# A change to a kernel

A Trainium2 kernel in raw Bass. Each change is traced through the code before it is run; then its result is given, and at the end why.

## The inputs

From the reference program:

~~~python
kernel_name = 'mk_xattn_seq_d1_seqx_r2_f32fa6'
~~~

The reference program's inputs, by name, type and shape:

~~~text
x: float32 [2, 2048, 640]
ctx_768: float32 [2, 128, 384]
L0_xattn_Wq: float32 [640, 640]
L0_xattn_Wk: float32 [384, 640]
L0_xattn_Wv: float32 [384, 640]
L0_xattn_Wq_ca: float32 [4, 640]
L0_xattn_Wk_ca: float32 [384, 640]
L0_xattn_Wv_ca: float32 [384, 640]
L0_xattn_Wout: float32 [640, 640]
L0_xattn_b_out: float32 [640]
~~~

## The kernel

This version passes the check below. Parts that the changes do not touch are left out, as marked.

~~~python
import numpy as np
import concourse.bass as bass
from concourse import mybir
from contextlib import ExitStack
F32, F32R = mybir.dt.float32, mybir.dt.float32r
ALU, ACT, AX = mybir.AluOpType, mybir.ActivationFunctionType, mybir.AxisListType
P = 128
B, S, H = 2, 2048, 640
NH, D = 8, 80
CAD = 384
NT = 4
NK = P - NT
SCALE = float(D) ** -0.5
TILES = S // P
KT = H // P
CT = CAD // P
SETS, R = 2, 4
BANK = 512
SLOTS = 32
HALF = H // 2
GROUPS = TILES // 2
G2 = 2 * P
YW = (NT - 1) * NH
YC = 2 * YW + 1
CW = 2 * NK + NH * NT
STRIDE = 1096
MMW = KT * STRIDE
QUADS = SETS * TILES
EW = R * CAD
E_BUFS, HI_BUFS, LO_BUFS = 3, 3, 2
UNITS = 2 * CT
UNITS_B = TILES * UNITS
V_BANK = (6, 2, 6)
OWN = 2
EARLY = 5
HERE = 3
LEFT = ({0: (0, 1), 1: (1,)}, {1: (2, 3), 2: (3,)})
RIGHT = ({2: (4,), 3: (4, 5)}, {3: (6,), 4: (6, 7)})
def head_pieces():
    return [[(h, max(h * D, j * P) - j * P, min((h + 1) * D, (j + 1) * P) - j * P) for h in range(NH)
             if h * D < (j + 1) * P and (h + 1) * D > j * P] for j in range(KT)]
def head_strips(pieces):
    before = [max([h * D - j * P for j in range(KT) for p in pieces[j] if p[0] == h] + [0]) for h in range(NH)]
    after = [max(P - D - (h * D - j * P) for j in range(KT) for p in pieces[j] if p[0] == h) for h in range(NH)]
    at = [before[0]]
    for h in range(1, NH):
        at.append(at[-1] + D + max(after[h - 1], before[h]))
    return at, at[-1] + D + max(after[NH - 1], 0)
def gather_pairs():
    index = np.linspace(0, CAD - 1, S).astype(np.int64)
    assert (index == (np.arange(S) * (CAD - 1)) // (S - 1)).all()
    return [(i, c) for i in range(TILES)
            for c in range(index[i * P] // P, index[i * P + P - 1] // P + 1)]
def y_left(k, j):
    return LEFT[k].get(j, ())
def y_right(k, j):
    return RIGHT[k].get(j, ())
def mm_at(j, k):
    if k == 0:
        return j * STRIDE, CW
    width = [3 * NK + YW * (len(y_left(a, j)) + len(y_right(a, j))) for a in range(2)]
    return j * STRIDE + CW + (width[0] if k == 2 else 0), width[k - 1]
def ps_at(j, k):
    return 0 if k == 0 else YW * (2 - len(y_left(k - 1, j)))
def s_at(j, h):
    k = 1 + h // 3 if h < 6 else 0
    at = mm_at(j, k)[0] + (YW * len(y_left(k - 1, j)) if k else 0)
    return at + (h % 3 if k else h - 6) * NK
def build(nc, x, ctx_in, wq, wk, wv, wqca, wkca, wvca, wout, bout, out):
# ... lines 70 to 76 left out
    with ctx:
        def sb(name, shape, dt=F32):
            return ctx.enter_context(nc.sbuf_tensor(name, shape, dt))
        def sem(name):
            return ctx.enter_context(nc.semaphore(name))
# ... lines 82 to 86 left out
        with nc.sbuf_tensor("wv_in", [P, 2, CT, H], F32) as wv_in:
            pass
        wo_hi = sb("wo_hi", [P, KT, H], F32R)
        with nc.sbuf_tensor("wo_in", [P, KT, H], F32) as wo_in:
            pass
        wo_lo = sb("wo_lo", [P, KT, H], F32R)
        v_tok = sb("v_tok", [P, B, H])
        vs_hi = sb("vs_hi", [P, strip_w], F32R)
        vs_lo = sb("vs_lo", [P, strip_w], F32R)
        with nc.sbuf_tensor("e_hi", [P, HI_BUFS, EW], F32R) as e_hi, nc.sbuf_tensor("vcab", [NH * NT, H], F32) as vcab:
            pass
        mm_hi = sb("mm_hi", [P, MMW], F32R)
        with (nc.sbuf_tensor("e_lo", [P, LO_BUFS, EW], F32R) as e_lo, nc.sbuf_tensor("e2nd", [P, EW], F32) as e2nd,
              nc.sbuf_tensor("ns0", [P, 2, CAD], F32) as ns0):
            pass
        mm_lo = sb("mm_lo", [P, MMW], F32R)
        xin = sb("xin", [P, 2, H])
        with nc.sbuf_tensor("kT", [P, NH, B * P], F32) as kT:
# ... lines 105 to 127 left out
        with (nc.sbuf_tensor("ctx_tok", [P, B, CAD], F32) as ctx_tok, nc.sbuf_tensor("ctxT", [P, CT, B, P], F32) as ctxT):
            pass
        with (nc.sbuf_tensor("ns1", [P, 2, CAD], F32) as ns1, nc.sbuf_tensor("p2T", [NH * NT, G2], F32) as p2T,
              nc.sbuf_tensor("e01", [P, 2, EW], F32) as e01):
            pass
        aTm = sb("aTm", [P, R, CAD], F32R)
        with (nc.sbuf_tensor("xT_used", [P, H], F32), nc.sbuf_tensor("tmp", [P, YW, NH, 2], F32) as tmp,
              nc.sbuf_tensor("tmp_rest", [P, H - 2 * NH * YW + H], F32), nc.sbuf_tensor("bias", [P, H], F32) as bias):
# ... lines 136 to 138 left out
        with nc.sbuf_tensor("wqT", [P, NH, H], F32) as wqT:
            with nc.sbuf_tensor("raw1", [P, KT * SETS, R, P], F32) as raw1:
                pass
            with (nc.sbuf_tensor("wk_in", [P, 2, CT, H], F32) as wk_in,
                  nc.sbuf_tensor("wq_in", [P, KT, H], F32) as wq_in, nc.sbuf_tensor("wqca_in", [NT, H], F32) as wqca_in,
                  nc.sbuf_tensor("v_ca", [B * NT, H], F32) as v_ca):
                pass
        with (nc.sbuf_tensor("pT_hi", [P, NH, G2], F32R) as pT_hi, nc.sbuf_tensor("pT_lo", [P, NH, G2], F32R) as pT_lo,
              nc.sbuf_tensor("oT_hi", [P, KT, G2], F32R) as oT_hi, nc.sbuf_tensor("oT_lo", [P, KT, G2], F32R) as oT_lo,
              nc.sbuf_tensor("res", [P, 2, H], F32) as res):
            pass
        gT = sb("gT", [P, SETS, S], F32R)
        ybuf = sb("ybuf", [P, TILES, 3 * NH // 2, YC], F32R)
        aTs = sb("aTs", [P, SETS, R, CAD], F32R)
        PS = ctx.enter_context(nc.psum_tensor("PS", [P, 8, BANK], F32))
        def flat(first, banks=2):
            return PS[:, first:first + banks, :].rearrange("p b n -> p (b n)")
        def slot(T, k):
            return (3 * T + k) % 4
        def s_ps(T, h):
            k = 1 + h // 3 if h < 6 else 0
            at = (2 * YW + h % 3 * NK) if k else (h - 6) * NK
            return PS[:, slot(T, k), at:at + NK]
        def g_ps(T):
            return PS[:, slot(T, 0), 2 * NK:CW].rearrange("p (h t) -> p h t", h=NH)
        def y_ps(T, k):
            at = slot(T, k) * BANK
            w = 2 * YW + 3 * NK
            return PS[:, :, :].rearrange("p b n -> p (b n)")[:, at:at + 2 * w].rearrange("p (a n) -> p a n", a=2)[:, :, 0:2 * YW]\
                .rearrange("p a (h d) -> p a h d", h=2)
        def y_to(i, k, lo):
            at = lo * (YW + 1)
            return ybuf[:, i].rearrange("p (a q t) d -> p q a t d", a=2, t=3)[:, k - 1, :, 1:3, at:at + YW]
        def y_of(i, h):
            m = h // 2
            rows = ybuf[:, i].rearrange("p k d -> p (k d)")
            return rows[:, (3 * m + 2) * YC:(3 * m + 3) * YC] if h % 2 else rows[:, 3 * m * YC:(3 * m + 2) * YC]
        def y_cols(h):
            return YC if h % 2 else 2 * YC
        def e_of(p):
            return e2nd[:, :] if p % E_BUFS == 2 else e01[:, p % E_BUFS, :]
        def sT_bank(p):
            return 3 * (p % 2)
        def mm_two(half, j, h):
            at, step = s_at(j, h), s_at(j, h + 1) - s_at(j, h)
            return half[:, at:at + 2 * step].rearrange("p (r k) -> p r k", r=2)[:, :, 0:NK]
        def mm_heads(half, j, k):
            at = s_at(j, (6, 0, 3)[k])
            n = 2 if k == 0 else 3
            return half[:, at:at + n * NK].rearrange("p (h k) -> p h k", h=n)
        def mm_g(half):
            return half[:, :].rearrange("p (j n) -> p j n", j=KT)[:, :, 2 * NK:CW]
        def y_runs(j):
            runs = []
            for k in range(2):
                at, w = mm_at(j, k + 1)
                if y_left(k, j):
                    runs.append((at, y_left(k, j)))
                if y_right(k, j):
                    runs.append((at + w - YW * len(y_right(k, j)), y_right(k, j)))
            return runs
        YRUNS = [(j, at, hs) for j in range(KT) for at, hs in y_runs(j)]
        def strip(half, j, h):
            at = strip_at[h] - (h * D - j * P)
            return half[:, at:at + P]
        def pT_ps_of(i):
            return flat((0, 2)[i]) if i < OWN else flat(4)
        def pT_rows(i):
            return NK if i < OWN else P
        def oT_bank(g, j):
            return (4, 0, 1, 6, 7)[j] if g == 0 else 6 + j % 2
        def out_bank(i):
            return 2 * (1 - i) if i < OWN else 2 * (i % 2)
        def ns_of(s):
            return (ns0, ns1)[s]
        raw_kept = nc.dram_tensor("raw_kept", (P, KT * NH, P), F32, kind="Internal").ap()
        ex_kept = nc.dram_tensor("ex_kept", (B, TILES, P, NH * P), F32, kind="Internal").ap()
# ... lines 216 to 229 left out
        sc_ps, neg_made, exp_made, yh_made, yl_made = sem("sc_ps"), sem("neg_made"), sem("exp_made"), sem("yh_made"), sem("yl_made")
# ... lines 231 to 236 left out
        aT_ps, aTa_made, aTd_made = sem("aT_ps"), sem("aTa_made"), sem("aTd_made")
        sT_ps, e_made, eha_made, ehd_made, elo_made, pv_done = (sem("sT_ps"), sem("e_made"), sem("eha_made"), sem("ehd_made"),
                                                                sem("elo_made"), sem("pv_done"))
        acc_done = sem("acc_done")
        nsa_made, nsd_made, nT_ps, rl_made, tmp_made, s2_made = (sem("nsa_made"), sem("nsd_made"), sem("nT_ps"), sem("rl_made"),
                                                                 sem("tmp_made"), sem("s2_made"))
        m2_made, s2d_made, e2_made, l2_made, r2_made, p2_made = (sem("m2_made"), sem("s2d_made"), sem("e2_made"), sem("l2_made"),
# ... lines 244 to 249 left out
        out_ps, xbias, res_made = sem("out_ps"), sem("xbias"), sem("res_made")
# ... lines 251 to 255 left out
        def _(sp):
            def load_x(b, i):
                sp.dma_start(xin[:, i % 2, :], x_rows[b * S + i * P:b * S + (i + 1) * P, :]).then_inc(x_in[i % 2], 16)
# ... lines 259 to 276 left out
            for b in range(B):
                for i in range(TILES):
                    T = b * TILES + i
# ... lines 280 to 292 left out
                def load_ex(i):
                    sp.dma_start(ex[:, i % 2].rearrange("p h k -> p (h k)"), ex_kept[b, i]).then_inc(ex_in[i % 2], 16)
# ... lines 295 to 300 left out
                for h in range(NH):
                    sp.dma_start(vcab[h * NT:(h + 1) * NT, h * D:(h + 1) * D], v_tok[NK:P, b, h * D:(h + 1) * D]).then_inc(vcab_in, 16)
                sp.wait_ge(pT_ps, b * TILES + 1)
                load_ex(2)
                sp.wait_ge(pv_done, (b + 1) * QUADS)
                sp.dma_start(bias[:, :], bout.partition_broadcast(P)).then_inc(bias_in, 16)
                sp.wait_ge(pT_ps, b * TILES + 2)
                load_ex(3)
                for i in range(TILES):
                    T = b * TILES + i
                    if i + 4 < TILES:
                        sp.wait_ge(pT_ps, T + 3)
                        load_ex(i + 4)
                    sp.wait_ge(res_made, T + 1)
                    sp.dma_start(out_rows[T * P:(T + 1) * P, :], res[:, i % 2, :]).then_inc(stored[i % 2], 16)
                    if i + 2 < TILES:
# ... lines 317 to 329 left out
        def _(pool):
# ... lines 331 to 355 left out
            def ones(shape, axes):
                view = one[:, 0:1]
                for a in range(axes):
                    view = view.unsqueeze(2)
                return view.broadcast_to(shape)
            def g_columns(b):
                nc.gpsimd.tensor_tensor(mm_g(mm_hi), wca[:, :, :, :].rearrange("p j h t -> p j (h t)"), ones([P, KT, NH * NT], 1),
                                        ALU.mult).then_inc(mmgh_made, 1)
                pool.wait_ge(mmgh_made, b + 1)
                nc.gpsimd.tensor_tensor(mm_g(mm_lo), wca[:, :, :, :].rearrange("p j h t -> p j (h t)"), mm_g(mm_hi).bitcast(F32),
                                        ALU.subtract).then_inc(mmy_made, 1)
# ... lines 367 to 383 left out
            def value_strips(b):
                for h in range(NH):
                    nc.gpsimd.tensor_tensor(vs_hi[:, strip_at[h]:strip_at[h] + D], v_tok[:, b, h * D:(h + 1) * D], ones([P, D], 0), ALU.mult)\
                        .then_inc(vsh_made, 1)
                for h in range(NH):
                    pool.wait_ge(vsh_made, b * NH + h + 1)
                    nc.gpsimd.tensor_tensor(vs_lo[:, strip_at[h]:strip_at[h] + D], v_tok[:, b, h * D:(h + 1) * D],
                                            vs_hi[:, strip_at[h]:strip_at[h] + D].bitcast(F32), ALU.subtract).then_inc(vsl_made, 1)
            def normalise(b, i):
                T = b * TILES + i
                pool.wait_ge(rinv_made, T + 1)
                nc.gpsimd.tensor_tensor(ex[:, i % 2, :, 0:NK], ex[:, i % 2, :, 0:NK],
                                        rinv[:, i % 2, :].unsqueeze(2).broadcast_to([P, NH, NK]), ALU.mult).then_inc(norm_made, 1)
# ... lines 397 to 412 left out
            for b in range(B):
# ... lines 414 to 435 left out
                def gathered(i):
                    T = b * TILES + i
                    pool.wait_ge(ex_in[i % 2], (b * GROUPS + i // 2 + 1) * 16)
                    pool.wait_ge(p2x_made, 2 * b + (1 if i < EARLY else 2))
                    nc.gpsimd.tensor_tensor(ex[:, i % 2, :, NK:P], p2x[:, i, :].rearrange("p (h t) -> p h t", h=NH), ones([P, NH, NT], 1),
                                            ALU.mult).then_inc(px_made, 1)
                def add_bias(i):
                    T = b * TILES + i
                    pool.wait_ge(x_in[i % 2], (b * TILES + GROUPS + i // 2 + 1) * 16)
                    nc.gpsimd.tensor_tensor(xin[:, i % 2, :], xin[:, i % 2, :], bias[:, :], ALU.add).then_inc(xbias, 1)
# ... lines 446 to 457 left out
        def _(act):
# ... lines 459 to 467 left out
            for b in range(B):
                def xT(i):
                    T = b * TILES + i
                    act.wait_ge(xT_ps, T + 1)
                    if i >= 2:
                        act.wait_ge(sc_ps, 3 * (T - 1))
                    nc.scalar.activation(xT_hi[:, i % 2].rearrange("p k n -> p (k n)"), flat(4)[:, 0:H], ACT.Copy).then_inc(xTh_made, 1)
                def exps(i, k):
                    T = b * TILES + i
# ... lines 477 to 492 left out
                def g(i):
                    T = b * TILES + i
                    act.wait_ge(gT_ps, T + 1)
                    nc.scalar.activation(gT[:, :, i * P:(i + 1) * P], PS[:, 5, P:P + SETS * P].rearrange("p (s n) -> p s n", s=SETS),
                                         ACT.Copy).then_inc(gT_made, 1)
                xT(0)
                if b:
                    for u in range(2):
                        act.wait_ge(stored[u], b * GROUPS * 16)
                xT(1)
                exps(0, 0)
                g(0)
                exps(0, 1)
                act.wait_ge(aTm_ps, b + 1)
                act.wait_ge(aTm_zero, b + 1)
                for r in range(R):
                    nc.scalar.activation(aTm[r * SLOTS:r * SLOTS + 16, r, :], PS[r * SLOTS:r * SLOTS + 16, 6, 0:CAD],
# ... lines 510 to 517 left out
                exps(TILES - 1, 2)
                act.wait_ge(aT_ps, 2 * b + 1)
                act.wait_ge(aTs_zero, 1)
                for r in (0, 2):
                    nc.scalar.activation(aTs[r * SLOTS:r * SLOTS + 18, 0, r, :], PS[r * SLOTS:r * SLOTS + 18, 6, 0:CAD], ACT.Copy)\
                        .then_inc(aTa_made, 1)
                def quad_exps(p):
                    N = b * QUADS + p
                    act.wait_ge(sT_ps, N + 1)
                    if p >= E_BUFS:
                        act.wait_ge(elo_made, N - E_BUFS + 1)
                    nc.scalar.activation(e_of(p), flat(sT_bank(p), 3), ACT.Exp, scale=SCALE).then_inc(e_made, 1)
                    if p % 2 == 0:
                        if p >= HI_BUFS:
                            act.wait_ge(pv_done, N - HI_BUFS + 1)
                        nc.scalar.activation(e_hi[:, p % HI_BUFS, :], flat(sT_bank(p), 3), ACT.Exp, scale=SCALE).then_inc(eha_made, 1)
                def take(s):
                    act.wait_ge(acc_done, b * SETS + s + 1)
                    nc.scalar.activation(ns_of(s)[0:2 * YC, 0, :], PS[0:2 * YC, 6, 0:CAD], ACT.Copy).then_inc(nsa_made, 1)
                for p in range(QUADS):
                    quad_exps(p)
                    if p == QUADS // 2 + 1:
                        take(0)
                def pT(i):
                    T, n = b * TILES + i, pT_rows(i)
                    act.wait_ge(pT_ps, T + 1)
                    if i >= 2:
                        act.wait_ge(oT_ps, (b * GROUPS + i // 2) * KT)
                    nc.scalar.activation(pT_hi[0:n, :, i % 2 * P:(i % 2 + 1) * P], pT_ps_of(i)[0:n].rearrange("p (h n) -> p h n", h=NH),
                                         ACT.Copy).then_inc(pTh_made, 1)
                def take_p2T():
                    act.wait_ge(p2x_ps, 2 * b + 1)
                    nc.scalar.activation(p2T[:, :], PS[0:NH * NT, 5, 0:G2], ACT.Copy).then_inc(p2T_made, 1)
                def take_p2x(n):
                    i0, i1, bank, at = ((OWN, EARLY, 5, G2), (EARLY, TILES, 7, 0))[n]
                    act.wait_ge(p2x_ps, 2 * b + n + 1)
                    nc.scalar.activation(p2x[:, i0:i1].rearrange("p i n -> p (i n)"), PS[:, bank, at:at + (i1 - i0) * 32], ACT.Copy)\
                        .then_inc(p2x_made, 1)
# ... lines 556 to 558 left out
                def oT(g):
                    if g:
                        act.wait_ge(out_ps, b * TILES + 2 * g)
                    for j in range(KT):
                        act.wait_ge(oT_ps, (b * GROUPS + g) * KT + j + 1)
                        nc.scalar.activation(oT_hi[:, j, :], PS[:, oT_bank(g, j), 0:G2], ACT.Copy).then_inc(oTh_made, 1)
                def soft2(n):
                    act.wait_ge(s2d_made, 2 * b + n + 1)
                    g0, g1 = ((0, NH), (NH, CT * NH))[n]
                    nc.scalar.activation(e2[:, g0:g1, :], e2[:, g0:g1, :], ACT.Exp, scale=-1.0).then_inc(e2_made, 1)
                def next_high(n):
                    j, k = n // 3, n % 3
                    nc.scalar.activation(mm_heads(mm_hi, j, k), mm_heads(mm_lo, j, k).bitcast(F32), ACT.Copy).then_inc(mmh_made, 1)
# ... lines 572 to 589 left out
        def _(dve):
# ... lines 591 to 615 left out
            for b in range(B):
                def xT(i):
                    T = b * TILES + i
                    dve.wait_ge(xTh_made, T + 1)
                    nc.vector.tensor_tensor(xT_lo[:, i % 2].rearrange("p k n -> p (k n)"), flat(4)[:, 0:H],
                                            xT_hi[:, i % 2].bitcast(F32).rearrange("p k n -> p (k n)"), ALU.subtract).then_inc(xTl_made, 1)
                def least(i, k):
                    T = b * TILES + i
                    dve.wait_ge(sc_ps, 3 * T + k + 1)
                    h0, h1 = ((6, 8), (0, 3), (3, 6))[k]
                    at = 2 * YW if k else 0
                    nc.vector.tensor_reduce(neg[:, i % 2, h0:h1], PS[:, slot(T, k), at:at + (h1 - h0) * NK].rearrange("p (h k) -> p h k", h=h1 - h0),
                                            AX.X, ALU.min).then_inc(neg_made, 1)
                def g_rep(T):
                    return g_ps(T).unsqueeze(2).broadcast_to([P, NH, 2, NT])
                def gs_half(i, lo):
                    return gs[:, i % 2, :, 8 * lo:8 * lo + 8].rearrange("p h (a t) -> p h a t", a=2)
                def g(i):
                    T = b * TILES + i
                    if T >= 2:
                        dve.wait_ge(gT_ps, T - 1)
                    nc.vector.tensor_copy(gs_half(i, 0).bitcast(F32R), g_rep(T)).then_inc(gsh_made, 1)
                    dve.wait_ge(gsh_made, T + 1)
                    nc.vector.tensor_tensor(gs_half(i, 1).bitcast(F32R), g_rep(T), gs_half(i, 0), ALU.subtract).then_inc(gs_made, 1)
                def y_low(i, k):
                    T = b * TILES + i
                    dve.wait_ge(exp_made, 3 * T + k + 1)
                    nc.vector.tensor_tensor(y_to(i, k, 1), y_ps(T, k), y_to(i, k, 0).bitcast(F32), ALU.subtract).then_inc(yl_made, 1)
                def inv(i):
                    T = b * TILES + i
                    dve.wait_ge(exp_made, 3 * T + 3)
                    if T >= 2:
                        dve.wait_ge(norm_made, T - 1)
                    nc.vector.reciprocal(rinv[:, i % 2, :], sums[:, i % 2, :]).then_inc(rinv_made, 1)
                def unit(i, n):
                    N = b * UNITS_B + i * UNITS + n
                    dve.wait_ge(mx_ps, N + 1)
                    nc.vector.tensor_reduce(mpart[:, n // 2, :, 2 * (n % 2):2 * (n % 2) + 2, i].rearrange("p s k -> p k s"),
                                            PS[:, 6 + N % 2, :].rearrange("p (k s n) -> p k s n", k=2, s=SETS), AX.X, ALU.max)\
                        .then_inc(mx_made, 1)
# ... lines 656 to 671 left out
                def as_half(c, lo):
                    return as_[:, c, :, 0:16].rearrange("p h (a l t) -> p h a l t", a=2, l=2)[:, :, :, lo, :]
                def ca(c):
                    return caT[:, c, b, :].unsqueeze(1).unsqueeze(1).broadcast_to([P, NH, 2, NT])
# ... lines 676 to 709 left out
                def as_max(t):
                    return as_[:, :, :, t].rearrange("p c h -> p (c h)")
# ... lines 712 to 718 left out
                for n, (s, r) in enumerate(((0, 1), (0, 3), (1, 0), (1, 1), (1, 2), (1, 3))):
                    if n % 2 == 0:
                        dve.wait_ge(aT_ps, 2 * b + s + 1)
                    nc.vector.tensor_copy(aTs[r * SLOTS:r * SLOTS + 18, s, r, :], PS[r * SLOTS:r * SLOTS + 18, 6 + s, 0:CAD]).then_inc(aTd_made, 1)
                inv(TILES - 1)
                def take(s):
                    dve.wait_ge(pv_done, b * QUADS + (s + 1) * TILES)
                    nc.vector.tensor_copy(ns_of(s)[0:2 * YC, 1, :], PS[0:2 * YC, 7, 0:CAD]).then_inc(nsd_made, 1)
                for p in range(QUADS):
                    N = b * QUADS + p
                    if p % 2:
                        dve.wait_ge(e_made, N + 1)
                        if p >= HI_BUFS:
                            dve.wait_ge(pv_done, N - HI_BUFS + 1)
                        nc.vector.tensor_copy(e_hi[:, p % HI_BUFS, :], e_of(p)).then_inc(ehd_made, 1)
                        dve.wait_ge(ehd_made, b * QUADS // 2 + p // 2 + 1)
                    else:
                        dve.wait_ge(eha_made, b * QUADS // 2 + p // 2 + 1)
                    if p >= LO_BUFS:
                        dve.wait_ge(pv_done, N - LO_BUFS + 1)
                    nc.vector.tensor_tensor(e_lo[:, p % LO_BUFS, :], e_of(p), e_hi[:, p % HI_BUFS, :].bitcast(F32), ALU.subtract)\
                        .then_inc(elo_made, 1)
                    if p == QUADS // 2:
                        take(0)
                take(1)
                def heads_sum(c):
                    ps = PS[:, 5 + c, 0:NH * YC].rearrange("p (h d) -> p h d", h=NH)
                    dve.wait_ge(nT_ps, CT * b + c + 1)
                    nc.vector.reciprocal(rl[:, c, :], ps[:, :, YW]).then_inc(rl_made, 1)
                    dve.wait_ge(rl_made, CT * b + c + 1)
                    for half in range(2):
                        last = nc.vector.tensor_tensor(tmp[:, :, :, half].rearrange("p d h -> p h d"), ps[:, :, half * (YW + 1):half * (YW + 1) + YW],
                                                       rl[:, c, :].unsqueeze(2).broadcast_to([P, NH, YW]), ALU.mult)
                    last.then_inc(tmp_made, 1)
                    dve.wait_ge(tmp_made, CT * b + c + 1)
                    nc.vector.tensor_reduce(s2[:, c * NH:(c + 1) * NH, 1:NT],
                                            tmp[:, :, :, :].rearrange("p (q t) h a -> p q t (h a)", t=NT - 1), AX.X, ALU.add).then_inc(s2_made, 1)
                def soft2(n):
                    g0, g1 = ((0, NH), (NH, CT * NH))[n]
                    dve.wait_ge(s2_made, CT * b + (1, CT)[n])
                    nc.vector.tensor_reduce(m2[:, g0:g1], s2[:, g0:g1, :], AX.X, ALU.min).then_inc(m2_made, 1)
                    dve.wait_ge(m2_made, 2 * b + n + 1)
                    nc.vector.tensor_tensor(e2[:, g0:g1, :], s2[:, g0:g1, :], m2[:, g0:g1].unsqueeze(2).broadcast_to([P, g1 - g0, NT]), ALU.subtract)\
                        .then_inc(s2d_made, 1)
                def probs2(n):
                    g0, g1 = ((0, NH), (NH, CT * NH))[n]
                    dve.wait_ge(e2_made, 2 * b + n + 1)
                    nc.vector.tensor_reduce(l2[:, g0:g1], e2[:, g0:g1, :], AX.X, ALU.add).then_inc(l2_made, 1)
                    dve.wait_ge(l2_made, 2 * b + n + 1)
                    nc.vector.reciprocal(r2[:, g0:g1], l2[:, g0:g1]).then_inc(r2_made, 1)
                    dve.wait_ge(r2_made, 2 * b + n + 1)
                    nc.vector.tensor_tensor(p2[:, :, :].rearrange("p c (h t) -> p (c h) t", t=NT)[:, g0:g1, :], e2[:, g0:g1, :],
                                            r2[:, g0:g1].unsqueeze(2).broadcast_to([P, g1 - g0, NT]), ALU.mult).then_inc(p2_made, 1)
                def pT(i):
                    T, n = b * TILES + i, pT_rows(i)
                    dve.wait_ge(pTh_made, T + 1)
                    nc.vector.tensor_tensor(pT_lo[0:n, :, i % 2 * P:(i % 2 + 1) * P], pT_ps_of(i)[0:n].rearrange("p (h n) -> p h n", h=NH),
                                            pT_hi[0:n, :, i % 2 * P:(i % 2 + 1) * P].bitcast(F32), ALU.subtract).then_inc(pTl_made, 1)
                def oT(g):
                    for j in range(KT):
                        dve.wait_ge(oTh_made, (b * GROUPS + g) * KT + j + 1)
                        nc.vector.tensor_tensor(oT_lo[:, j, :], PS[:, oT_bank(g, j), 0:G2], oT_hi[:, j, :].bitcast(F32), ALU.subtract)\
                            .then_inc(oTl_made, 1)
                def add_x(i):
                    T, u = b * TILES + i, i % 2
                    dve.wait_ge(out_ps, T + 1)
                    dve.wait_ge(xbias, T + 1)
                    if T >= 2:
                        dve.wait_ge(stored[u], (b * GROUPS + i // 2) * 16)
                    nc.vector.tensor_tensor(res[:, u, :].rearrange("p (f n) -> p f n", f=2), PS[:, out_bank(i):out_bank(i) + 2, 0:HALF],
                                            xin[:, u, :].rearrange("p (f n) -> p f n", f=2), ALU.add).then_inc(res_made, 1)
                def next_low(n):
                    j, k = n // 3, n % 3
                    dve.wait_ge(mmh_made, 4 * KT + n + 1)
                    nc.vector.tensor_tensor(mm_heads(mm_lo, j, k), mm_heads(mm_lo, j, k).bitcast(F32), mm_heads(mm_hi, j, k).bitcast(F32), ALU.subtract)\
                        .then_inc(mml_made, 1)
# ... lines 795 to 818 left out
        def _(pe):
# ... lines 820 to 864 left out
            for b in range(B):
                def xT(i):
                    T = b * TILES + i
                    pe.wait_ge(x_in[i % 2], (b * TILES + i // 2 + 1) * 16)
                    if i >= 2:
                        pe.wait_ge(gT_made, T - 1)
                    if i >= 1:
                        pe.wait_ge(xTl_made, T)
                    for j in range(KT):
                        last = nc.tensor.transpose(flat(4)[:, j * P:(j + 1) * P], xin[:, i % 2, j * P:(j + 1) * P], ident[:, :])
                    last.then_inc(xT_ps, 1)
                def g_stack(i):
                    T = b * TILES + i
                    if i + 1 < TILES:
                        pe.wait_ge(xTl_made, T + 2)
                    pe.wait_ge(gs_made, T + 1)
                    for s in range(SETS):
                        last = nc.tensor.transpose(PS[:, 5, P + s * P:P + (s + 1) * P],
                                                   gs[:, i % 2, s * R:(s + 1) * R, :].rearrange("p r n -> p (r n)"), ident[:, :])
                    last.then_inc(gT_ps, 1)
                def unit(i, n):
                    N = b * UNITS_B + i * UNITS + n
                    if n == 0:
                        pe.wait_ge(gT_made, b * TILES + i + 1)
                    if N >= 2:
                        pe.wait_ge(mx_made, N - 1)
                    c, r0 = n // 2, 2 * (n % 2)
                    for k in range(2):
                        last = mul(PS[:, 6 + N % 2, k * G2:(k + 1) * G2].rearrange("p (s n) -> p s n", s=SETS), aTm[:, r0 + k, c * P:(c + 1) * P],
                                   gT[:, :, i * P:(i + 1) * P], start=True, stop=True)
                    last.then_inc(mx_ps, 1)
                AT = (3, 12, 21, 35, 39, 43)
                def step(i):
                    T = b * TILES + i
# ... lines 899 to 968 left out
                                                   as_[:, c, s * R:(s + 1) * R, :].rearrange("p r n -> p (r n)"), ident[:, :])
                    last.then_inc(aT_ps, 1)
                def sT(p):
                    N = b * QUADS + p
                    s, kt = p // TILES, p % TILES
                    if p == 0:
                        pe.wait_ge(exp_made, 3 * (b + 1) * TILES - 2)
                        pe.wait_ge(yl_made, 2 * (b + 1) * TILES - 1)
                    elif p == 1:
                        pe.wait_ge(yl_made, 2 * (b + 1) * TILES)
                    elif p % 2 == 0:
                        pe.wait_ge(eha_made, b * QUADS // 2 + p // 2)
                    else:
                        pe.wait_ge(e_made, N - 1)
                    for r in range(R):
                        if p == 0 and r % 2:
                            pe.wait_ge(aTd_made, 6 * b + r // 2 + 1)
                        elif p == 0:
                            pe.wait_ge(aTa_made, 2 * b + r // 2 + 1)
                        if p == TILES:
                            pe.wait_ge(aTd_made, 6 * b + 3 + r)
                        at = r * CAD
                        while at < (r + 1) * CAD:
                            to = min((r + 1) * CAD, (at // BANK + 1) * BANK)
                            last = mul(flat(sT_bank(p), 3)[:, at:to], gT[:, s, kt * P:(kt + 1) * P], aTs[:, s, r, at - r * CAD:to - r * CAD],
                                       start=True, stop=True, skip_group_check=True)
                            at = to
                    last.then_inc(sT_ps, 1)
                def pv(p):
                    N = b * QUADS + p
                    s, kt = p // TILES, p % TILES
                    if p == 0:
                        pe.wait_ge(z_made, b + 1)
                        pe.wait_ge(aTa_made, 2 * (b + 1))
                        pe.wait_ge(aTd_made, 6 * (b + 1))
                        pe.wait_ge(mx_made, (b + 1) * UNITS_B)
                    if p % 2:
                        pe.wait_ge(ehd_made, b * QUADS // 2 + p // 2 + 1)
                    else:
                        pe.wait_ge(eha_made, b * QUADS // 2 + p // 2 + 1)
                    for r in range(R):
                        if kt == 0 and s == 1 and r == 0:
                            pe.wait_ge(nsa_made, SETS * b + 1)
                        if kt == 0 and s == 1 and r == 2:
                            pe.wait_ge(nsd_made, SETS * b + 1)
                        mul(PS[0:y_cols(r), 6 + r // 2, 0:CAD], y_of(kt, s * R + r), e_hi[:, p % HI_BUFS, r * CAD:(r + 1) * CAD],
                            start=(kt == 0 and r % 2 == 0), stop=False, skip_group_check=True)
                    pe.wait_ge(elo_made, N + 1)
                    for r in range(R):
                        last = mul(PS[0:y_cols(r), 6 + r // 2, 0:CAD], y_of(kt, s * R + r), e_lo[:, p % LO_BUFS, r * CAD:(r + 1) * CAD],
                                   start=False, stop=(kt == TILES - 1 and r % 2 == 1), skip_group_check=True)
                        if kt == TILES - 1 and r == 1:
                            last.then_inc(acc_done, 1)
                    last.then_inc(pv_done, 1)
                def nT(c):
                    for n in range(2 * SETS):
                        last = nc.tensor.transpose(PS[:, 5 + c, n * 2 * YC:(n + 1) * 2 * YC], ns_of(n // 2)[0:2 * YC, n % 2, c * P:(c + 1) * P],
                                                   ident[0:2 * YC, 0:2 * YC])
                    last.then_inc(nT_ps, 1)
                def gather(ns, n):
                    i0, bank, first = ((OWN, 5, G2), (EARLY, 7, 0))[n]
                    for m in ns:
                        i, c = pairs[m]
                        at = first + (i - i0) * 32
                        last = mul(PS[:, bank, at:at + 32], sel[:, m, :], p2[:, c, :], skip_group_check=True,
                                   start=(m == 0 or pairs[m - 1][0] != i), stop=(m + 1 == len(pairs) or pairs[m + 1][0] != i))
                    last.then_inc(p2x_ps, 1)
                def pT(i):
                    T, n = b * TILES + i, pT_rows(i)
                    if i < OWN:
                        pe.wait_ge(ex_in[i], (b * GROUPS + 1) * 16)
                        if i == 0:
                            pe.wait_ge(eha_made, (b + 1) * QUADS // 2)
                        else:
                            pe.wait_ge(e_made, (b + 1) * QUADS)
                    else:
                        pe.wait_ge(px_made, b * (TILES - OWN) + i - OWN + 1)
                        pe.wait_ge(pTl_made, T)
                    for h in range(NH):
                        last = nc.tensor.transpose(pT_ps_of(i)[0:n, h * P:(h + 1) * P], ex[:, i % 2, h, 0:n], ident[:, :])
                    last.then_inc(pT_ps, 1)
                sT(0)
                sT(1)
                for p in range(QUADS):
                    if p + 2 < QUADS:
                        sT(p + 2)
                    else:
                        pT(p + 2 - QUADS)
                    pv(p)
                pe.wait_ge(nsa_made, SETS * (b + 1))
                pe.wait_ge(nsd_made, SETS * (b + 1))
                nT(0)
                def own_heads():
# ... lines 1062 to 1080 left out
                    for j in range(KT):
                        mul(PS[:, oT_bank(0, j), 0:G2], vcab[:, j * P:(j + 1) * P], p2T[:, :], start=False, stop=True,
                            skip_group_check=True).then_inc(oT_ps, 1)
                def heads_T(g):
                    pe.wait_ge(pTl_made, b * TILES + 2 * g + 2)
# ... lines 1086 to 1096 left out
                def output(g, u):
                    T = b * TILES + 2 * g + u
                    if g:
                        pe.wait_ge(res_made, T if g == 1 and u == 0 else T - 1)
                    else:
                        pe.wait_ge(oTl_made, (b * GROUPS) * KT + (1, KT)[u])
                    for j in range(KT):
                        pe.wait_ge(oTl_made, (b * GROUPS + g) * KT + j + 1)
                        if g + 1 == GROUPS and u and j + 1 == KT and b + 1 < B:
                            next_xT()
                        for n, (l, rr) in enumerate(((oT_hi, wo_hi), (oT_hi, wo_lo), (oT_lo, wo_hi))):
                            for f in range(2):
                                last = mul(PS[:, out_bank(2 * g + u) + f, 0:HALF], l[:, j, u * P:(u + 1) * P], rr[:, j, f * HALF:(f + 1) * HALF],
                                           start=(j == 0 and n == 0), stop=(j == KT - 1 and n == 2))
                    last.then_inc(out_ps, 1)
                def next_xT():
                    pe.wait_ge(x_in[0], (b + 1) * TILES * 16 + 16)
                    pe.wait_ge(pTl_made, (b + 1) * TILES)
                    for j in range(KT):
                        last = nc.tensor.transpose(flat(4)[:, j * P:(j + 1) * P], xin[:, 0, j * P:(j + 1) * P], ident[:, :])
                    last.then_inc(xT_ps, 1)
# ... lines 1118 to 1138 left out
_INS = ['x', 'ctx_768', 'L0_xattn_Wq', 'L0_xattn_Wk', 'L0_xattn_Wv', 'L0_xattn_Wq_ca', 'L0_xattn_Wk_ca', 'L0_xattn_Wv_ca',
        'L0_xattn_Wout', 'L0_xattn_b_out']
def kernel(**inputs):
# ... lines 1142 to 1145 left out
    for name in _INS:
        a = np.ascontiguousarray(inputs[name])
        arrays[f"in_{name}"] = a
        args.append(nc.dram_tensor(f"in_{name}", a.shape, mybir.dt.from_np(a.dtype), kind="ExternalInput").ap())
    args.append(nc.dram_tensor("out_0", (B, S, H), F32, kind="ExternalOutput").ap())
# ... lines 1151 to 1154 left out
~~~

## The check

Each version is built for the chip and then run in the instruction-level simulator with its race detector on. The run must end, and the outputs must be finite and agree with the reference within bounds. A version can fail by a data race, a semaphore race, a deadlock, NaN or inf, wrong values, a read of memory that it has not written, or a refusal by the build. The simulator fills memory that was never written with NaN and refuses most reads of bytes that still belong to an earlier tile. The race detector takes semaphore waits and drains, with what follows from them, as order. Queue order serves between TensorE's matmuls and transposes, except in the row-tile case below; on another engine it does not order a compute instruction's write after an earlier compute instruction's read, whatever the distance. It also counts as data races, when nothing orders them, two engines on one PSUM bank and 32-partition quadrant, reads included; two matmuls from different row tiles of one tiling mode into one bank and quadrant; and two Pool instructions in which different Q7 cores both read or both write the same 16 partitions, the cores being counted from each operand's start partition. A wait on an engine's compute instruction covers its earlier compute instructions. Most reads of SBUF or PSUM bytes last written under another tensor's name are refused, padding included.

## Change 1, to the kernel above

~~~diff
--- before.py
+++ after.py
@@ -25,9 +25,10 @@
 CW = 2 * NK + NH * NT
 STRIDE = 1096
 MMW = KT * STRIDE
-QUADS = SETS * TILES
-EW = R * CAD
-E_BUFS, HI_BUFS, LO_BUFS = 3, 3, 2
+PAIRS = SETS * TILES * R // 2
+EW = 2 * CAD
+BUFS = 4
+RING = 3
 UNITS = 2 * CT
 UNITS_B = TILES * UNITS
 V_BANK = (6, 2, 6)
@@ -93,11 +94,10 @@
         v_tok = sb("v_tok", [P, B, H])
         vs_hi = sb("vs_hi", [P, strip_w], F32R)
         vs_lo = sb("vs_lo", [P, strip_w], F32R)
-        with nc.sbuf_tensor("e_hi", [P, HI_BUFS, EW], F32R) as e_hi, nc.sbuf_tensor("vcab", [NH * NT, H], F32) as vcab:
+        with nc.sbuf_tensor("e_hi", [P, BUFS, EW], F32R) as e_hi, nc.sbuf_tensor("vcab", [NH * NT, H], F32) as vcab:
             pass
         mm_hi = sb("mm_hi", [P, MMW], F32R)
-        with (nc.sbuf_tensor("e_lo", [P, LO_BUFS, EW], F32R) as e_lo, nc.sbuf_tensor("e2nd", [P, EW], F32) as e2nd,
-              nc.sbuf_tensor("ns0", [P, 2, CAD], F32) as ns0):
+        with (nc.sbuf_tensor("e_lo", [P, BUFS, EW], F32R) as e_lo, nc.sbuf_tensor("ns0", [P, 2, CAD], F32) as ns0):
             pass
         mm_lo = sb("mm_lo", [P, MMW], F32R)
         xin = sb("xin", [P, 2, H])
@@ -128,7 +128,7 @@
         with (nc.sbuf_tensor("ctx_tok", [P, B, CAD], F32) as ctx_tok, nc.sbuf_tensor("ctxT", [P, CT, B, P], F32) as ctxT):
             pass
         with (nc.sbuf_tensor("ns1", [P, 2, CAD], F32) as ns1, nc.sbuf_tensor("p2T", [NH * NT, G2], F32) as p2T,
-              nc.sbuf_tensor("e01", [P, 2, EW], F32) as e01):
+              nc.sbuf_tensor("e", [P, BUFS, EW], F32) as e):
             pass
         aTm = sb("aTm", [P, R, CAD], F32R)
         with (nc.sbuf_tensor("xT_used", [P, H], F32), nc.sbuf_tensor("tmp", [P, YW, NH, 2], F32) as tmp,
@@ -175,10 +175,8 @@
             return rows[:, (3 * m + 2) * YC:(3 * m + 3) * YC] if h % 2 else rows[:, 3 * m * YC:(3 * m + 2) * YC]
         def y_cols(h):
             return YC if h % 2 else 2 * YC
-        def e_of(p):
-            return e2nd[:, :] if p % E_BUFS == 2 else e01[:, p % E_BUFS, :]
         def sT_bank(p):
-            return 3 * (p % 2)
+            return 2 * (p % RING)
         def mm_two(half, j, h):
             at, step = s_at(j, h), s_at(j, h + 1) - s_at(j, h)
             return half[:, at:at + 2 * step].rearrange("p (r k) -> p r k", r=2)[:, :, 0:NK]
@@ -202,13 +200,13 @@
             at = strip_at[h] - (h * D - j * P)
             return half[:, at:at + P]
         def pT_ps_of(i):
-            return flat((0, 2)[i]) if i < OWN else flat(4)
+            return flat((2, 0)[i]) if i < OWN else flat(4)
         def pT_rows(i):
             return NK if i < OWN else P
         def oT_bank(g, j):
-            return (4, 0, 1, 6, 7)[j] if g == 0 else 6 + j % 2
+            return (4, 2, 3, 6, 7)[j] if g == 0 else 6 + j % 2
         def out_bank(i):
-            return 2 * (1 - i) if i < OWN else 2 * (i % 2)
+            return 2 * (i % 2)
         def ns_of(s):
             return (ns0, ns1)[s]
         raw_kept = nc.dram_tensor("raw_kept", (P, KT * NH, P), F32, kind="Internal").ap()
@@ -237,7 +235,6 @@
         aT_ps, aTa_made, aTd_made = sem("aT_ps"), sem("aTa_made"), sem("aTd_made")
         sT_ps, e_made, eha_made, ehd_made, elo_made, pv_done = (sem("sT_ps"), sem("e_made"), sem("eha_made"), sem("ehd_made"),
                                                                 sem("elo_made"), sem("pv_done"))
-        acc_done = sem("acc_done")
         nsa_made, nsd_made, nT_ps, rl_made, tmp_made, s2_made = (sem("nsa_made"), sem("nsd_made"), sem("nT_ps"), sem("rl_made"),
                                                                  sem("tmp_made"), sem("s2_made"))
         m2_made, s2d_made, e2_made, l2_made, r2_made, p2_made = (sem("m2_made"), sem("s2d_made"), sem("e2_made"), sem("l2_made"),
@@ -302,7 +299,7 @@
                     sp.dma_start(vcab[h * NT:(h + 1) * NT, h * D:(h + 1) * D], v_tok[NK:P, b, h * D:(h + 1) * D]).then_inc(vcab_in, 16)
                 sp.wait_ge(pT_ps, b * TILES + 1)
                 load_ex(2)
-                sp.wait_ge(pv_done, (b + 1) * QUADS)
+                sp.wait_ge(pv_done, (b + 1) * PAIRS)
                 sp.dma_start(bias[:, :], bout.partition_broadcast(P)).then_inc(bias_in, 16)
                 sp.wait_ge(pT_ps, b * TILES + 2)
                 load_ex(3)
@@ -521,22 +518,24 @@
                 for r in (0, 2):
                     nc.scalar.activation(aTs[r * SLOTS:r * SLOTS + 18, 0, r, :], PS[r * SLOTS:r * SLOTS + 18, 6, 0:CAD], ACT.Copy)\
                         .then_inc(aTa_made, 1)
-                def quad_exps(p):
-                    N = b * QUADS + p
+                def pair_exps(p):
+                    N = b * PAIRS + p
                     act.wait_ge(sT_ps, N + 1)
-                    if p >= E_BUFS:
-                        act.wait_ge(elo_made, N - E_BUFS + 1)
-                    nc.scalar.activation(e_of(p), flat(sT_bank(p), 3), ACT.Exp, scale=SCALE).then_inc(e_made, 1)
+                    if p >= BUFS:
+                        act.wait_ge(elo_made, N - BUFS + 1)
+                    ps = PS[:, sT_bank(p):sT_bank(p) + 2, 0:CAD]
+                    nc.scalar.activation(e[:, p % BUFS, :].rearrange("p (r n) -> p r n", r=2), ps, ACT.Exp, scale=SCALE).then_inc(e_made, 1)
                     if p % 2 == 0:
-                        if p >= HI_BUFS:
-                            act.wait_ge(pv_done, N - HI_BUFS + 1)
-                        nc.scalar.activation(e_hi[:, p % HI_BUFS, :], flat(sT_bank(p), 3), ACT.Exp, scale=SCALE).then_inc(eha_made, 1)
+                        if p >= BUFS:
+                            act.wait_ge(pv_done, N - BUFS + 1)
+                        nc.scalar.activation(e_hi[:, p % BUFS, :].rearrange("p (r n) -> p r n", r=2), ps, ACT.Exp, scale=SCALE)\
+                            .then_inc(eha_made, 1)
                 def take(s):
-                    act.wait_ge(acc_done, b * SETS + s + 1)
+                    act.wait_ge(pv_done, b * PAIRS + (s + 1) * PAIRS // 2 - 1)
                     nc.scalar.activation(ns_of(s)[0:2 * YC, 0, :], PS[0:2 * YC, 6, 0:CAD], ACT.Copy).then_inc(nsa_made, 1)
-                for p in range(QUADS):
-                    quad_exps(p)
-                    if p == QUADS // 2 + 1:
+                for p in range(PAIRS):
+                    pair_exps(p)
+                    if p == PAIRS // 2 + 1:
                         take(0)
                 def pT(i):
                     T, n = b * TILES + i, pT_rows(i)
@@ -722,23 +721,23 @@
                     nc.vector.tensor_copy(aTs[r * SLOTS:r * SLOTS + 18, s, r, :], PS[r * SLOTS:r * SLOTS + 18, 6 + s, 0:CAD]).then_inc(aTd_made, 1)
                 inv(TILES - 1)
                 def take(s):
-                    dve.wait_ge(pv_done, b * QUADS + (s + 1) * TILES)
+                    dve.wait_ge(pv_done, b * PAIRS + (s + 1) * PAIRS // 2)
                     nc.vector.tensor_copy(ns_of(s)[0:2 * YC, 1, :], PS[0:2 * YC, 7, 0:CAD]).then_inc(nsd_made, 1)
-                for p in range(QUADS):
-                    N = b * QUADS + p
+                for p in range(PAIRS):
+                    N = b * PAIRS + p
                     if p % 2:
                         dve.wait_ge(e_made, N + 1)
-                        if p >= HI_BUFS:
-                            dve.wait_ge(pv_done, N - HI_BUFS + 1)
-                        nc.vector.tensor_copy(e_hi[:, p % HI_BUFS, :], e_of(p)).then_inc(ehd_made, 1)
-                        dve.wait_ge(ehd_made, b * QUADS // 2 + p // 2 + 1)
+                        if p >= BUFS:
+                            dve.wait_ge(pv_done, N - BUFS + 1)
+                        nc.vector.tensor_copy(e_hi[:, p % BUFS, :], e[:, p % BUFS, :]).then_inc(ehd_made, 1)
+                        dve.wait_ge(ehd_made, b * PAIRS // 2 + p // 2 + 1)
                     else:
-                        dve.wait_ge(eha_made, b * QUADS // 2 + p // 2 + 1)
-                    if p >= LO_BUFS:
-                        dve.wait_ge(pv_done, N - LO_BUFS + 1)
-                    nc.vector.tensor_tensor(e_lo[:, p % LO_BUFS, :], e_of(p), e_hi[:, p % HI_BUFS, :].bitcast(F32), ALU.subtract)\
+                        dve.wait_ge(eha_made, b * PAIRS // 2 + p // 2 + 1)
+                        if p >= BUFS:
+                            dve.wait_ge(pv_done, N - BUFS + 1)
+                    nc.vector.tensor_tensor(e_lo[:, p % BUFS, :], e[:, p % BUFS, :], e_hi[:, p % BUFS, :].bitcast(F32), ALU.subtract)\
                         .then_inc(elo_made, 1)
-                    if p == QUADS // 2:
+                    if p == PAIRS // 2:
                         take(0)
                 take(1)
                 def heads_sum(c):
@@ -969,56 +968,51 @@
                                                    as_[:, c, s * R:(s + 1) * R, :].rearrange("p r n -> p (r n)"), ident[:, :])
                     last.then_inc(aT_ps, 1)
                 def sT(p):
-                    N = b * QUADS + p
-                    s, kt = p // TILES, p % TILES
+                    N = b * PAIRS + p
+                    s, kt, q = p // (2 * TILES), p // 2 % TILES, p % 2
                     if p == 0:
                         pe.wait_ge(exp_made, 3 * (b + 1) * TILES - 2)
-                        pe.wait_ge(yl_made, 2 * (b + 1) * TILES - 1)
+                        pe.wait_ge(yl_made, 2 * (b + 1) * TILES - 2)
                     elif p == 1:
                         pe.wait_ge(yl_made, 2 * (b + 1) * TILES)
-                    elif p % 2 == 0:
-                        pe.wait_ge(eha_made, b * QUADS // 2 + p // 2)
-                    else:
-                        pe.wait_ge(e_made, N - 1)
-                    for r in range(R):
-                        if p == 0 and r % 2:
-                            pe.wait_ge(aTd_made, 6 * b + r // 2 + 1)
-                        elif p == 0:
-                            pe.wait_ge(aTa_made, 2 * b + r // 2 + 1)
-                        if p == TILES:
-                            pe.wait_ge(aTd_made, 6 * b + 3 + r)
-                        at = r * CAD
-                        while at < (r + 1) * CAD:
-                            to = min((r + 1) * CAD, (at // BANK + 1) * BANK)
-                            last = mul(flat(sT_bank(p), 3)[:, at:to], gT[:, s, kt * P:(kt + 1) * P], aTs[:, s, r, at - r * CAD:to - r * CAD],
-                                       start=True, stop=True, skip_group_check=True)
-                            at = to
+                    elif p >= RING and (p - RING) % 2 == 0:
+                        pe.wait_ge(eha_made, b * PAIRS // 2 + (p - RING) // 2 + 1)
+                    elif p >= RING:
+                        pe.wait_ge(e_made, N - RING + 1)
+                    for r in range(2):
+                        if kt == 0 and s == 0 and r:
+                            pe.wait_ge(aTd_made, 6 * b + q + 1)
+                        elif kt == 0 and s == 0:
+                            pe.wait_ge(aTa_made, 2 * b + q + 1)
+                        else:
+                            if kt == 0:
+                                pe.wait_ge(aTd_made, 6 * b + 3 + 2 * q + r)
+                        last = mul(PS[:, sT_bank(p) + r, 0:CAD], gT[:, s, kt * P:(kt + 1) * P], aTs[:, s, 2 * q + r, :],
+                                   start=True, stop=True)
                     last.then_inc(sT_ps, 1)
                 def pv(p):
-                    N = b * QUADS + p
-                    s, kt = p // TILES, p % TILES
+                    N = b * PAIRS + p
+                    s, kt, q = p // (2 * TILES), p // 2 % TILES, p % 2
                     if p == 0:
                         pe.wait_ge(z_made, b + 1)
                         pe.wait_ge(aTa_made, 2 * (b + 1))
                         pe.wait_ge(aTd_made, 6 * (b + 1))
                         pe.wait_ge(mx_made, (b + 1) * UNITS_B)
-                    if p % 2:
-                        pe.wait_ge(ehd_made, b * QUADS // 2 + p // 2 + 1)
+                    if kt == 0 and s == 1 and q:
+                        pe.wait_ge(nsd_made, SETS * b + 1)
+                    elif kt == 0 and s == 1:
+                        pe.wait_ge(nsa_made, SETS * b + 1)
+                    if q:
+                        pe.wait_ge(ehd_made, b * PAIRS // 2 + p // 2 + 1)
                     else:
-                        pe.wait_ge(eha_made, b * QUADS // 2 + p // 2 + 1)
-                    for r in range(R):
-                        if kt == 0 and s == 1 and r == 0:
-                            pe.wait_ge(nsa_made, SETS * b + 1)
-                        if kt == 0 and s == 1 and r == 2:
-                            pe.wait_ge(nsd_made, SETS * b + 1)
-                        mul(PS[0:y_cols(r), 6 + r // 2, 0:CAD], y_of(kt, s * R + r), e_hi[:, p % HI_BUFS, r * CAD:(r + 1) * CAD],
-                            start=(kt == 0 and r % 2 == 0), stop=False, skip_group_check=True)
+                        pe.wait_ge(eha_made, b * PAIRS // 2 + p // 2 + 1)
+                    for r in range(2):
+                        mul(PS[0:y_cols(r), 6 + q, 0:CAD], y_of(kt, s * R + 2 * q + r), e_hi[:, p % BUFS, r * CAD:(r + 1) * CAD],
+                            start=(kt == 0 and r == 0), stop=False, skip_group_check=True)
                     pe.wait_ge(elo_made, N + 1)
-                    for r in range(R):
-                        last = mul(PS[0:y_cols(r), 6 + r // 2, 0:CAD], y_of(kt, s * R + r), e_lo[:, p % LO_BUFS, r * CAD:(r + 1) * CAD],
-                                   start=False, stop=(kt == TILES - 1 and r % 2 == 1), skip_group_check=True)
-                        if kt == TILES - 1 and r == 1:
-                            last.then_inc(acc_done, 1)
+                    for r in range(2):
+                        last = mul(PS[0:y_cols(r), 6 + q, 0:CAD], y_of(kt, s * R + 2 * q + r), e_lo[:, p % BUFS, r * CAD:(r + 1) * CAD],
+                                   start=False, stop=(kt == TILES - 1 and r == 1), skip_group_check=True)
                     last.then_inc(pv_done, 1)
                 def nT(c):
                     for n in range(2 * SETS):
@@ -1038,23 +1032,24 @@
                     if i < OWN:
                         pe.wait_ge(ex_in[i], (b * GROUPS + 1) * 16)
                         if i == 0:
-                            pe.wait_ge(eha_made, (b + 1) * QUADS // 2)
+                            pe.wait_ge(e_made, (b + 1) * PAIRS - 2)
                         else:
-                            pe.wait_ge(e_made, (b + 1) * QUADS)
+                            pe.wait_ge(e_made, (b + 1) * PAIRS)
                     else:
                         pe.wait_ge(px_made, b * (TILES - OWN) + i - OWN + 1)
                         pe.wait_ge(pTl_made, T)
                     for h in range(NH):
                         last = nc.tensor.transpose(pT_ps_of(i)[0:n, h * P:(h + 1) * P], ex[:, i % 2, h, 0:n], ident[:, :])
                     last.then_inc(pT_ps, 1)
-                sT(0)
-                sT(1)
-                for p in range(QUADS):
-                    if p + 2 < QUADS:
-                        sT(p + 2)
-                    else:
-                        pT(p + 2 - QUADS)
+                for p in range(RING):
+                    sT(p)
+                for p in range(PAIRS):
+                    if p + RING < PAIRS:
+                        sT(p + RING)
+                    elif p + 2 >= PAIRS:
+                        pT(p + 2 - PAIRS)
                     pv(p)
+                pe.wait_ge(eha_made, (b + 1) * PAIRS // 2)
                 pe.wait_ge(nsa_made, SETS * (b + 1))
                 pe.wait_ge(nsd_made, SETS * (b + 1))
                 nT(0)
@@ -1097,7 +1092,7 @@
                 def output(g, u):
                     T = b * TILES + 2 * g + u
                     if g:
-                        pe.wait_ge(res_made, T if g == 1 and u == 0 else T - 1)
+                        pe.wait_ge(res_made, T - 1)
                     else:
                         pe.wait_ge(oTl_made, (b * GROUPS) * KT + (1, KT)[u])
                     for j in range(KT):
~~~

### Trace

1. The hunks in order.
 - Constants: `PAIRS` = 64, `EW` = 768, `BUFS` = 4, `RING` = 3.
 - SBUF: `e_hi` becomes 4×768 with `vcab` after it. `e_lo` becomes 4×768, `e2nd` goes and `ns0` moves down. `e` [P,4,768] replaces `e01`.
 - PSUM maps: `sT_bank` = 2*(p%3); `pT_ps_of`, `oT_bank(0,·)` and `out_bank` swap banks 0/1 with 2/3.
 - Semaphores: `acc_done` is removed, and the SP wait for `bias` uses PAIRS.
 - ACT: `pair_exps` and `take`.
 - DVE: the hi/lo loop and `take`.
 - PE: `sT`, `pv`, the `pT` waits, the driver loop, one `eha_made` wait before `nT(0)`, and the `res_made` wait in `output`.

2. SBUF layout, in floats. `e` is 3072, exactly the size of `e01`, with `ns1` and `p2T` still ahead of it, so it covers the same bytes. `e_hi` shrinks from 4608 to 3072 and `e_lo` stays 3072. Nothing grows. `vcab` now lies at 3072..3712 of `mm_hi` (before, 4608..5248), and `ns0` at 3072..3840 of `mm_lo` (before, 4608..5376).

3. Does the move put `ns0` or `vcab` under an early write for the next batch? With STRIDE 1096, the g columns of j=3 are 3536..3568, inside both; before, those of j=4 (4632..4664) were inside both. The y runs of j=2 are 2844..2892. Those of j=3 are 3940..3988 and 4360..4384. None falls in the new ranges; the old ranges held none either (j=4: 5408..5456). Head columns are written by `next_high` and by `next_low`, whose own `mmh_made` wait sits late. In SP's printed lines nothing reloads `mm_lo` between `vcab` and `wait_ge(res_made, T + 1)`, which comes after `nT(0)`. Part of the ordering (`own_heads`, `y_columns`, the reload) is left out, so only geometry can be settled: the conflict pattern stays the same.

4. sT(0), banks 0 and 1. For T=15, 3T%4=1, so k=0,1,2 used banks 1,2,3; tile 14's k=2 used bank 0. `exp_made >= 48(b+1)-2` is tile 15's k=0. `yl_made >= 32(b+1)-2` is all of tile 14, hence bank 0 is free of DVE's `y_low`. Bank 1 holds no y columns. DVE's g read there precedes the aTd increment awaited before the r=1 matmul, which is the one writing bank 1. The lowered count fits the smaller footprint.

5. sT(1), banks 2,3: `yl_made >= 32(b+1)` covers tile 15's k=1,2 and, through DVE's `exp_made` waits, the ACT reads. sT(2), banks 4,5, has no branch of its own, since p=2 is below RING. Is anything left reading there? The old sT(1) entered banks 4,5 on the same `yl_made` wait, and that wait now stands earlier on the PE queue. The printed `g_stack` and `unit` also had PE wait for `xTl_made` and `gT_made`, the readers of `flat(4)` and bank 5.

6. The ring. sT(3) reuses banks 0,1 of pair 0: `eha_made >= 32b+1`, and ACT's second exp follows the first, so both reads are covered. sT(4): `e_made >= N-2`, so count 2, pair 1; odd pairs are copied by DVE from SBUF `e`, so PSUM has no other reader. sT(35): `eha_made` 32b+17 is pair 32. sT(63): (60)//2+1=31 is pair 60. Correct.

7. aTs waits. For s=0, entries 0,2 wait for aTa 2b+q+1 and entries 1,3 for aTd 6b+q+1, matching DVE's first two copies. For s=1, 6b+3+2q+r gives 3..6. At p=32 and 33 kt is 0, so both are taken.

8. SBUF ring. ACT overwrites e[p%4] after `elo_made >= N-3`, that is, pair p-4's subtraction, which follows its copy. Even `e_hi` waits for `pv_done >= N-3`, pair p-4. An odd pair waits for the same before the copy, so does its `e_lo` write escape? It comes after that wait on the same queue. Even pairs wait separately inside `else`. DVE's own earlier read of e_hi[p%4] is ordered too: pv(p-4) waited for `elo_made`. ACT writes only even slots and DVE only odd ones. The Trainium skill's PSUM page bars GpSimd from PSUM, and two engines from one bank and quadrant at the same time; here DVE's copy and subtraction read only SBUF.

9. New operands. `PS[:, bank:bank+2, 0:384]` and the rearranged `e` are both [P,2,384]. Each score matmul is 384 fp32 in one bank, within the 512 limit of the PSUM page of the Trainium skill. The highest start is 4+1=5.

10. Accumulators. Pair q goes to bank 6+q. At kt=0, r=0 starts over 98 rows, touching all four quadrants; r=1 adds into 49 rows with bits set there. pv(32) starts bank 6 after nsa 2b+1; pv(33) starts bank 7 after nsd 2b+1. ACT's take(0) waits for 64b+31, pair 30, the last in bank 6. DVE's waits for 64b+32, pair 31, the last in bank 7. For s=1 the counts are 63 and 64.

11. Can those takes deadlock? ACT reaches take(0) after pair 33, which needs sT(33), issued before pv(30), and elo of pair 29. DVE reaches it after elo(32), needing eha(32) and pv(28). pv(31) needs ehd and elo of 31, both earlier. PE at p=32 first issues sT(35), needing eha(32), done before ACT's take. At p=33, sT(36) needs e(33), also before it. Every wait points backwards.

12. Tail. The last banks are 61→2,3, 62→4,5 and 63→0,1. pT(0) goes out at p=62 to banks 2,3 with e_made 64(b+1)-2, which is pair 61. pT(1) at p=63 goes to banks 0,1 and needs all e. At p=61 neither branch fires. nT(0) in bank 5 and oT j=0 in bank 4 need both exps of pair 62: `pe.wait_ge(eha_made, (b + 1) * PAIRS // 2)` gives that.

13. Output banks. Before: pT(0) and oT j=1,2 shared 0,1; pT(1) and output 0 shared 2,3; output 1 followed oT. After: the same roles with the two pairs exchanged, so unseen waits in `own_heads`, counted by tile, keep their meaning. Now output(1,0) uses bank 0, last used by tile 0: `res_made >= T-1` = 16b+1 is tile 0. output(1,1) uses bank 2, tile 1: 16b+2. The dropped special case belonged to the old reversed mapping. The banks for tiles 14 and 15 are as before, so the start of the next batch is unaffected.

14. Counts across batches: eha, ehd 32 per batch, e, elo, pv_done 64. `b * PAIRS // 2` is 32b. The `bias` load waits for 64(b+1), all pv. `acc_done` has no use left in the printed code.

15. Weighing. No data race, cycle or wrong index was found. The riskiest new access is sT(2) on banks 4,5 with no wait of its own; it is closed by `pe.wait_ge(yl_made, 2 * (b + 1) * TILES)` in sT(1). The remaining risk is the shifted `vcab` and `ns0` against left-out lines. The forecast is a pass.

Verdict before the run: it passes the check (chance of passing: 86 in 100).

### Result

The version passed the check. It also gave the right result on a Trainium2 chip.

## Why change 1 passed

A near version failed with a data race:

~~~text
PsumBankConflict: PSUM bank conflict (core 0): PE WRITE(PS) and the earlier Activation READ(PS) both use PSUM bank 0, partitions 0-31, and nothing orders them: the earlier instruction is Activation instruction #343 and engine PE is only synchronized with Activation instructions through #342.
Prior Instruction I-1485 : ACT Activation wait:S[elo_made]>=60 out=[dt.float32@e_set+2304:[[3072, 128], [1, 768]]] in=[dt.float32@PS_set:[[4096, 128], [512, 2], [1, 384]], 0, 0.11180339887498948, 0] func=ActivationFunctionType.Exp  update:S[e_made]++1
[cut]
~~~

From that version to this one:

~~~diff
--- before.py
+++ after.py
@@ -201,11 +201,11 @@
             return half[:, at:at + P]
         def pT_ps_of(i):
-            return flat((0, 2)[i]) if i < OWN else flat(4)
+            return flat((2, 0)[i]) if i < OWN else flat(4)
         def pT_rows(i):
             return NK if i < OWN else P
         def oT_bank(g, j):
-            return (4, 0, 1, 6, 7)[j] if g == 0 else 6 + j % 2
+            return (4, 2, 3, 6, 7)[j] if g == 0 else 6 + j % 2
         def out_bank(i):
-            return 2 * (1 - i) if i < OWN else 2 * (i % 2)
+            return 2 * (i % 2)
         def ns_of(s):
             return (ns0, ns1)[s]
@@ -1033,5 +1033,5 @@
                         pe.wait_ge(ex_in[i], (b * GROUPS + 1) * 16)
                         if i == 0:
-                            pe.wait_ge(eha_made, (b + 1) * PAIRS // 2)
+                            pe.wait_ge(e_made, (b + 1) * PAIRS - 2)
                         else:
                             pe.wait_ge(e_made, (b + 1) * PAIRS)
@@ -1050,4 +1050,5 @@
                         pT(p + 2 - PAIRS)
                     pv(p)
+                pe.wait_ge(eha_made, (b + 1) * PAIRS // 2)
                 pe.wait_ge(nsa_made, SETS * (b + 1))
                 pe.wait_ge(nsd_made, SETS * (b + 1))
@@ -1092,5 +1093,5 @@
                     T = b * TILES + 2 * g + u
                     if g:
-                        pe.wait_ge(res_made, T if g == 1 and u == 0 else T - 1)
+                        pe.wait_ge(res_made, T - 1)
                     else:
                         pe.wait_ge(oTl_made, (b * GROUPS) * KT + (1, KT)[u])
~~~

The easiest place to break is the hand-over from the score ring to the transposes. With `return 2 * (p % RING)`, the last pairs land as follows: 61 in banks 2,3; 62 in banks 4,5; 63 in banks 0,1. `pT(0)` is issued at p=62, after sT(63) has been queued. It writes banks 2,3 under `pe.wait_ge(e_made, (b + 1) * PAIRS - 2)`, which is pair 61, an odd pair whose only PSUM reader is that one exp. `pT(1)` takes banks 0,1 after all 64 exps. That wait also covers both exps of pair 62, which stand earlier on ACT, so banks 4,5 are free for `nT(0)`; the later `pe.wait_ge(eha_made, (b + 1) * PAIRS // 2)` states this again.

The near version put `pT(0)` in banks 0,1 behind `eha_made` at 32(b+1), which is pair 62. The message's Activation has `elo_made>=60` and `e_set+2304`, slot 3, so it is pair 63 with b=0, reading from bank 0. It is #343. PE was ordered only through #342, the ACT instruction before it, which by the code is pair 62's second exp. The printed part of the message does not name the PE writer, but the code leaves only `pT(0)`: after sT(63) it is the one PE write to bank 0 before `pT(1)`'s wait for all exps.

The deciding rule is in the message and the skill's PSUM page: two engines on one bank and quadrant need an order. The slot arithmetic is in the code.

The trace in hindsight. The forecast was right. Step 12 decided it: it placed pairs 61, 62 and 63 in banks 2,3, then 4,5, then 0,1, and matched each to its wait. Recounted, `e_made` at 62 for b=0 is pair 61, and `eha_made` at 32 is pair 62. Step 15 named sT(2) as the riskiest access, while the near run points to the ring's tail, which step 12 had closed. Steps 3 and 13 rested partly on left-out lines: the ordering around `vcab` and `ns0`, and the waits in `own_heads`. The pass settles both for the checker, and the correct chip run agrees.

To carry over. When a PSUM ring changes its depth or bank map, compute which banks the last few items occupy, and check that each first user after the ring waits for the last reader of its own banks rather than for a neighbouring item.
